# A change to a kernel

A Trainium2 kernel in raw Bass. Each change is traced through the code before it is run; then its result is given, and at the end why.

## The inputs

From the reference program:

~~~python
kernel_name = 'mk_gnn_ffn_d4_gnn_r32_2f7deb'
~~~

The reference program's inputs, by name, type and shape:

~~~text
x: float32 [625, 256]
src: int32 [10000]
dst: int32 [10000]
edge_type_2: int32 [10000]
L0_gnn_W_l: float32 [256, 256]
L0_gnn_W_r: float32 [256, 256]
L0_gnn_b_r: float32 [256]
L0_ffn_ln1_w: float32 [256]
L0_ffn_ln2_w: float32 [256]
L0_ffn_wq: float32 [256, 256]
L0_ffn_wk: float32 [128, 256]
L0_ffn_wv: float32 [128, 256]
L0_ffn_wo: float32 [256, 256]
L0_ffn_router_w: float32 [8, 256]
L0_ffn_w1: float32 [8, 682, 256]
L0_ffn_w2: float32 [8, 256, 682]
L0_ffn_w3: float32 [8, 682, 256]
L1_gnn_W_rel: float32 [2, 256, 256]
L1_gnn_b_rel: float32 [2, 256]
L1_gnn_W_ih: float32 [1024, 256]
L1_gnn_b_ih: float32 [1024]
L1_gnn_b_hh: float32 [1024]
L1_gnn_W1: float32 [128, 256]
L1_gnn_b1: float32 [128]
L1_gnn_W2: float32 [128, 128]
L1_gnn_b2: float32 [128]
L1_gnn_W3: float32 [256, 128]
L1_gnn_b3: float32 [256]
L1_ffn_gamma: float32 [256]
L1_ffn_beta: float32 [256]
L1_ffn_Wr: float32 [256, 8]
L1_ffn_br: float32 [8]
L1_ffn_W1: float32 [8, 256, 512]
L1_ffn_b1: float32 [8, 512]
L1_ffn_W2: float32 [8, 512, 256]
L1_ffn_b2: float32 [8, 256]
L2_gnn_W_u: float32 [8, 256]
L2_gnn_b_u: float32 [8]
L2_gnn_W_v: float32 [8, 256]
L2_ffn_router_w: float32 [8, 256]
L2_ffn_w1: float32 [8, 256, 256]
L2_ffn_b1: float32 [8, 256]
L2_ffn_w2: float32 [8, 256, 256]
L2_ffn_b2: float32 [8, 256]
L3_gnn_dWl1: float32 [3, 256, 256]
L3_gnn_dWr1: float32 [3, 256, 256]
L3_gnn_db1: float32 [3, 256]
L3_gnn_dWl2: float32 [3, 256, 256]
L3_gnn_dWr2: float32 [3, 256, 256]
L3_gnn_db2: float32 [3, 256]
L3_gnn_pool_w: float32 [3, 256]
L3_gnn_uWl1: float32 [2, 256, 256]
L3_gnn_uWr1: float32 [2, 256, 256]
L3_gnn_ub1: float32 [2, 256]
L3_gnn_uWl2: float32 [2, 256, 256]
L3_gnn_uWr2: float32 [2, 256, 256]
L3_gnn_ub2: float32 [2, 256]
L3_ffn_W1: float32 [256, 1024]
L3_ffn_b1: float32 [1024]
L3_ffn_Wg: float32 [1024, 8]
L3_ffn_bg: float32 [8]
L3_ffn_Wd: float32 [8, 1024, 256]
L3_ffn_bd: float32 [8, 256]
~~~

## The kernel

This version passes the check below. Parts that the changes do not touch are left out, as marked.

~~~python
from contextlib import ExitStack
import numpy as np
import concourse.bass as bass
from concourse import mybir
F32 = mybir.dt.float32
BF16 = mybir.dt.bfloat16
F16 = mybir.dt.float16
I32 = mybir.dt.int32
ALU = mybir.AluOpType
ACT = mybir.ActivationFunctionType
AX = mybir.AxisListType
N = 625
D = 256
E = 10000
TP = 125
NT = N // TP
KD = D // 128
NX = 8
# ... lines 19 to 30 left out
NEG = -1.0e30
NORMS = 12
def tiles(n):
    return [(t, t * TP, min(TP, n - t * TP)) for t in range(-(-n // TP))]
class Fields:
    def __init__(self, *fields):
        self.at, self.size = {}, 0
# ... lines 38 to 43 left out
CONST = Fields(("ident", 128), ("ones", 128), ("iota", 626), ("cos", NT * 64), ("sin", NT * 64),
# ... lines 45 to 48 left out
COLS = Fields(("ln1_w", KD), ("ln2_w", KD), ("b_rel", 2 * KD), ("b_ih", 6), ("b_hh", 6), ("g_b1", 1), ("g_b2", 1),
# ... lines 50 to 53 left out
WG = Fields(*[(f"d{m}{k}_{i}", KD * D) for i in range(3) for k in (1, 2) for m in "lr"],
            *[(f"u{m}{k}_{i}", KD * D) for i in range(2) for k in (1, 2) for m in "lr"])
SLOT0 = KD * (2 * FULL0 + TAIL0) + M0 * D
def build(nc, io, out):
    with ExitStack() as ctx:
        def sb(name, shape, dt=F32):
            return ctx.enter_context(nc.sbuf_tensor(name, shape, dt))
        def sem(name):
            return ctx.enter_context(nc.semaphore(name))
# ... lines 63 to 76 left out
        ST = sb("ST", [128, KD, N])
        AT = sb("AT", [TP, NT, N])
        MB = sb("MB", [128, NT * N])
        arena = sb("arena", [128, max(2 * NT * N, WG.size)])
        ring = sb("ring", [128, 2, SLOT0])
        HT = sb("HT", [128, 8 * N])
        col = sb("col", [TP, 256])
        gate = sb("gate", [TP, 6, NT, NX])
# ... lines 85 to 90 left out
        inside_ready, ranges_ready = sem("inside_ready"), sem("ranges_ready")
        power = sb("power", [TP, NT])
        scratch = sb("scratch", [TP, 2 * NT * NX * NX])
        power_set, cell_in, tanh_in, tanh_in_read, tanh_out = (
            sem(x) for x in ("power_set", "cell_in", "tanh_in", "tanh_in_read", "tanh_out"))
        A0T = arena[0:TP, 0:NT * N].rearrange("p (t n) -> p t n", t=NT)
        A1T = arena[0:TP, NT * N:2 * NT * N].rearrange("p (t n) -> p t n", t=NT)
        AR = (A0T, A1T)
        PS = ctx.enter_context(nc.psum_tensor("PS", [128, 8, 512], F32))
        PF = PS[:, :, :].rearrange("p b n -> p (b n)")
        ident = CONST(const, "ident")
# ... lines 102 to 104 left out
        const_in, w0_in, x_in, edges_in, small_in, gnn3_in, w1_3_in = (
            sem(n) for n in ("const_in", "w0_in", "x_in", "edges_in", "small_in", "gnn3_in", "w1_3_in"))
        slot_in = [sem(f"slot_in{b}") for b in range(2)]
        out_done = sem("out_done")
        act_full, act_free = sem("act_full"), sem("act_free")
        dve_full, dve_free = sem("dve_full"), sem("dve_free")
        chain = sem("chain")
        onehots, edge_mm = sem("onehots"), sem("edge_mm")
        adj_full, adj_copied, adj_copied_act = sem("adj_full"), sem("adj_copied"), sem("adj_copied_act")
        var_ready, rstd_ready = sem("var_ready"), sem("rstd_ready")
        xn_ready = sem("xn_ready")
        gnn_weights_used = sem("gnn_weights_used")
        layer_done = sem("layer_done")
        zeros_ready, at_ready, rope_ready = sem("zeros_ready"), sem("at_ready"), sem("rope_ready")
        root_full = sem("root_full")
        root_ready = sem("root_ready")
        scores_full, nmax_ready, probs_ready = sem("scores_full"), sem("nmax_ready"), sem("probs_ready")
        pt_full, pt_copied, y_out_full, y_taken = (sem(x) for x in ("pt_full", "pt_copied", "y_out_full", "y_taken"))
        logit_ready, exp_ready, comb_ready = sem("logit_ready"), sem("exp_ready"), sem("comb_ready")
        hid_full, hid_free, y_full, y_used = ({L: sem(f"{x}{L}") for L in range(4)}
                                              for x in ("hid_full", "hid_free", "y_full", "y_used"))
# ... lines 126 to 134 stand in the diff
            size = int(np.prod(shape))
            v = tensor[0:parts, at:at + size]
            if len(shape) == 2:
                v = v.rearrange("p (a b) -> p a b", a=shape[0])
            if len(shape) == 3:
                v = v.rearrange("p (a b c) -> p a b c", a=shape[0], b=shape[1])
            return v
        gate64 = view(scratch, 0, TP, 2, NT, NX * NX)
        nodes = view(MB, 0, TP, 3 * ET).bitcast(I32).rearrange("p (a e) -> p a e", a=3)
        nodef = view(MB, 3 * ET, TP, 3, ET)
        iota16 = view(MB, 6 * ET, TP, 313).bitcast(F16)
        src_hot = HT[0:TP, 0:GE * 313].bitcast(BF16).rearrange("p (q n) -> p q n", q=GE)
        dst_hot = HT[0:TP, GE * 313:GE * (313 + TP)].bitcast(BF16).rearrange("p (q n) -> p q n", q=GE)
        inside = view(HT, 2000, TP, NT, ET)
        local = view(HT, 2400, TP, NT, ET)
        work = HT[0:1, 2800:2800 + 3 * NT * NG + 4 * NT]
        qkT = view(HT, 0, 128, 3, N)
        probs = view(HT, 3 * N, TP, 2, N)
        pT = view(HT, 5 * N, TP, 2, NT, TP)
        qk = view(MB, 0, TP, NT, 384)
        vv = view(MB, NT * 384, TP, NT, 128)
        rope = view(ROOT[:, :, :].rearrange("p t n -> p (t n)"), 0, TP, 2, 384)
        attn = XWE
        msg = (XWE, ROOT)
# ... lines 159 to 170 stand in the diff
        XL = {1: view(MB, 0, TP, 3, D), 2: view(MB, 768, TP, 2, D), 3: view(MB, 1280, TP, 1, D)}
        XLT = {1: view(MB, 1536, 128, KD, 313), 2: view(MB, 2162, 128, KD, 157)}
        SKIP = {0: view(ring[:, 0, :], 8 * D, TP, NT, D), 1: view(ring[:, 1, :], 8 * D, TP, 3, D)}
        PT = view(HT, 0, TP, NT, 313)
        BM = view(HT, NT * 313, TP, NT, 313)
        ADJ = {1: view(HT, 2 * NT * 313, TP, 3, 313), 2: view(HT, (2 * NT + 3) * 313, TP, 2, 157)}
        silu_flat = silu[:, :, :].rearrange("p a n -> p (a n)")
        diag = view(silu_flat, 0, TP, NT, TP)
# ... lines 179 to 189 stand in the diff
            n = {"a": 0, "v": 0, "xn": 0}
            def act_bank():
                if n["a"] >= 4:
                    pe.wait_ge(act_free, n["a"] - 3)
                n["a"] += 1
                return (n["a"] - 1) % 4
            def dve_bank():
                if n["v"] >= 4:
                    pe.wait_ge(dve_free, n["v"] - 3)
                n["v"] += 1
                return 4 + (n["v"] - 1) % 4
            def emptied():
                pe.wait_ge(act_free, n["a"])
                pe.wait_ge(dve_free, n["v"])
            def transposes(src, rows_=N, wait=True):
                ts = tiles(rows_)
                for part in (ts[:4], ts[4:]):
                    if not part:
                        continue
                    banks = dve_bank(), act_bank()
                    for t, c0, c in part:
# ... lines 211 to 213 left out
                        mm = [pe.transpose(PS[:, banks[k], c0 - part[0][1]:c0 - part[0][1] + c],
                                           src[0:c, t, k * 128:(k + 1) * 128], ident[0:c, 0:c]) for k in range(KD)]
                    mm[0].then_inc(dve_full, 1)
                    mm[1].then_inc(act_full, 1)
            def row(name):
                return ROWS(rows, name, 1) if name in ROWS.at else ROWS3(rows3, name, 1)
# ... lines 220 to 222 left out
            def sage_projected(src_t, wl, rows_):
                for t, c0, c in tiles(rows_):
                    bank = dve_bank()
# ... lines 226 to 228 left out
                    mm.then_inc(dve_full, 1)
# ... lines 230 to 234 left out
            def sage_sums(adj, rows_, adj_tiles=False):
                ts = tiles(rows_)
                pe.wait_ge(dve_free, n["v"])
                for t, c0, c in ts:
# ... lines 239 to 244 left out
                    mm.then_inc(dve_full, 1)
            def sage(src_t, adj, wl, wr_, bias, rows_):
                sage_projected(src_t, wl, rows_)
                for t, c0, c in tiles(rows_):
                    root_tile(act_bank(), src_t, wr_, bias, c0, c).then_inc(act_full, 1)
                sage_sums(adj, rows_)
            def logits(src_t, w, kk):
# ... lines 252 to 256 left out
                mm.then_inc(dve_full, 1)
            def logits_turned(src_t, w, kk):
# ... lines 259 to 265 left out
                pe.wait_ge(act_free, n["a"])
                for t, c0, c in tiles(N):
                    mm = pe.transpose(PS[0:TP, bank, t * NX:(t + 1) * NX], combT[:, c0:c0 + c], ident[0:NX, 0:NX])
                mm.then_inc(dve_full, 1)
            def bias2(which):
# ... lines 271 to 277 left out
                pe.wait_ge(act_free, n["a"])
                pe.wait_ge(y_used[which], 5 + NX * NT)
                for t in range(NT):
                    bank = dve_bank()
                    pe.matmul(PS[0:TP, bank, 0:D], combT[:, t * TP:(t + 1) * TP], b2s[:, (which - 1) * D:which * D],
                              start=True, stop=True).then_inc(dve_full, 1)
# ... lines 284 to 293 left out
            def edges():
# ... lines 295 to 299 left out
                mm.then_inc(dve_full, 4)
# ... lines 301 to 338 left out
            def layer0_attention():
# ... lines 340 to 342 left out
                for t, c0, c in tiles(N):
# ... lines 344 to 347 left out
                    mm.then_inc(dve_full, 1)
                for t, c0, c in tiles(N):
# ... lines 350 to 354 left out
                    mm.then_inc(dve_full, 1)
                emptied()
                steps = [(h, t) for h in range(4) for t in range(NT)]
                def scores(n_):
                    h, t = steps[n_]
                    p0, blk, base, keys = 64 * (h // 2), h % 2, (n_ % 2) * 2, (t + 1) * TP
                    if n_ >= 2:
                        pe.wait_ge(probs_ready, n_ - 1)
# ... lines 363 to 375 left out
                def turn(n_):
                    h, t = steps[n_]
                    q, pt = n_ % 2, 4 + 2 * (n_ % 2)
                    pe.wait_ge(probs_ready, n_ + 1)
                    if n_ >= 2:
                        pe.wait_ge(pt_copied, n_ - 1)
                        pe.wait_ge(y_taken, n_ - 1)
                    for kb in range(t + 1):
                        at = pt * 512 + kb * 128
                        mm = pe.transpose(PF[0:TP, at:at + TP], probs[:, q, kb * TP:(kb + 1) * TP],
                                          ident[0:TP, 0:TP])
                    mm.then_inc(pt_full, 1)
                def output(n_):
                    h, t = steps[n_]
                    q, pt = n_ % 2, 4 + 2 * (n_ % 2)
                    pe.wait_ge(pt_copied, n_ + 1)
                    for kb in range(t + 1):
                        mm = pe.matmul(PS[0:TP, pt + 1, 256:320], pT[:, q, kb, :],
                                       vv[:, kb, (h // 2) * 64:(h // 2 + 1) * 64],
                                       start=(kb == 0), stop=(kb == t))
                    mm.then_inc(y_out_full, 1)
# ... lines 397 to 404 left out
                pe.wait_ge(y_taken, len(steps))
# ... lines 406 to 408 left out
                for t, c0, c in tiles(N):
# ... lines 410 to 413 left out
                    mm.then_inc(dve_full, 1)
# ... lines 415 to 471 left out
            def layer1_gnn():
# ... lines 473 to 475 left out
                for r in range(2):
                    feature_major(w_rel[:, r], KD, KD, XT)
                    pe.wait_ge(act_free, n["a"])
                    for t, c0, c in tiles(N):
# ... lines 480 to 483 left out
                        bias_row(bank, c, D, "l1_b_rel", off=r * D).then_inc(dve_full, 1)
# ... lines 485 to 494 left out
                pe.wait_ge(act_free, n["a"])
                pe.sem_inc(gnn_weights_used, 1)
                feature_major(wv(w1, W1, "w_ih", KD), KD, 6, ST)
                pe.wait_ge(cell_ready, 2)
                feature_major(wv(w1, W1, "w1", KD), KD, 1, XT)
                pe.wait_ge(act_free, n["a"])
                feature_major(wv(w1, W1, "w2", 1), 1, 1, ST[:, 0:1, :])
                pe.wait_ge(act_free, n["a"])
                for t, c0, c in tiles(N):
                    bank = dve_bank()
                    pe.matmul(PS[0:c, bank, 0:D], ST[:, 1, c0:c0 + c], W1(w1, "w3"), start=True, stop=False)
                    bias_row(bank, c, D, "l1_b3").then_inc(dve_full, 1)
                emptied()
                pe.sem_inc(gnn_weights_used, 1)
# ... lines 509 to 514 left out
            def layer2_gnn():
                for d in range(NT):
                    for part in (range(4), range(4, 5)):
                        bank = act_bank()
                        for s in part:
                            mm = pe.transpose(PS[0:TP, bank, (s - part[0]) * TP:(s - part[0] + 1) * TP],
                                              AT[:, s, d * TP:(d + 1) * TP], ident[0:TP, 0:TP])
                        mm.then_inc(act_full, 1)
                transposes(XN)
                emptied()
                for c0, c in HALVES:
                    bank = act_bank()
                    for k in range(KD):
                        mm = pe.matmul(PS[0:NX, bank, 0:c], wv(wr, WR, "wu", KD)[:, k, :], XT[:, k, c0:c0 + c],
# ... lines 529 to 590 stand in the diff
                logits(XT, wv(wr, WR, "l2", KD), KD)
                moe(2, 2, KD * D)
                bias2(2)
            def gw(name):
                return wv(arena, WG, name, KD)
            def layer3_gnn():
                pe.wait_ge(gnn3_in, 32)
                for i in range(3):
                    rows_, kept = LEVELS[i], LEVELS[i + 1]
                    ts, ks = tiles(rows_), tiles(kept)
                    xin, xt = (XN, XT) if i == 0 else (XL[i], XLT[i])
                    adj = AT if i == 0 else ADJ[i]
# ... lines 603 to 607 left out
                    sage(ST, adj, gw(f"dl2_{i}"), gw(f"dr2_{i}"), f"l3_db2_{i}", rows_)
# ... lines 609 to 613 left out
                    for part in (ts[:4], ts[4:]):
                        if not part:
                            continue
                        bank = dve_bank()
# ... lines 618 to 620 left out
                        mm.then_inc(dve_full, 1)
                    pe.wait_ge(perm_ready, i + 1)
                    for kt, k0, kc in ks:
                        bank = dve_bank()
# ... lines 625 to 627 left out
                        mm.then_inc(dve_full, 1)
                    if i < 2:
# ... lines 630 to 635 left out
                        pe.wait_ge(act_free, n["a"])
# ... lines 637 to 645 left out
                for i in (1, 0):
# ... lines 647 to 657 left out
                    def combine(wl, wr_, bias, other):
                        for t, c0, c in ts:
# ... lines 660 to 667 left out
                            bias_row(bank, c, D, bias).then_inc(dve_full, 1)
                    pe.wait_ge(cmt_cleared, 1)
                    running_mean(src, small)
                    for t, c0, c in ts:
                        if c0 < small:
# ... lines 673 to 676 left out
                            mm.then_inc(dve_full, 1)
# ... lines 678 to 697 left out
            pe.sem_inc(edge_mm, GE * NG + GE)
# ... lines 699 to 709 left out
        def _(dve):
            n = {"v": 0, "chain": 0, "root": 0, "norm": 0}
            def link(ins):
                n["chain"] += 1
                ins.then_inc(chain, 1)
                dve.wait_ge(chain, n["chain"])
            def taken(ins):
                ins.then_inc(dve_free, 1)
            def bank():
                n["v"] += 1
                dve.wait_ge(dve_full, n["v"])
                return 4 + (n["v"] - 1) % 4
            def own_banks():
                dve.wait_ge(dve_free, n["v"])
            def rstd(power_base):
                n["norm"] += 1
                power_base.then_inc(var_ready, 1)
                dve.wait_ge(rstd_ready, n["norm"])
            def turned(pt):
                return PF[0:TP, pt * 512:pt * 512 + NT * 128].rearrange("p (k n) -> p k n", k=NT)[:, :, 0:TP]
# ... lines 730 to 772 left out
            def take_transposes(dst, rows_=N, scale=None, bias=None):
                ts = tiles(rows_)
                for part in (ts[:4], ts[4:]):
                    if not part:
                        continue
                    c0, c1 = part[0][1], part[-1][1] + part[-1][2]
# ... lines 779 to 790 left out
            def sage(rows_, level, first, finish):
                ts = tiles(rows_)
                rd = 80 + 8 * level
                for t, c0, c in ts:
# ... lines 795 to 800 left out
                    ins = dve.scalar_tensor_tensor(ROOT[0:c, t, :], PS[0:c, b, 0:D], col[0:c, rd + t:rd + t + 1],
# ... lines 802 to 815 left out
            def gating(L):
# ... lines 817 to 823 left out
                dve.sem_inc(y_used[L], 5)
                if L == 0:
                    dve.sem_inc(hid_free[0], 2)
                link(dve.tensor_reduce(s5[0], lg, AX.X, ALU.max))
                dve.tensor_tensor(ev, lg, wide(s5[0]), ALU.subtract).then_inc(logit_ready, 1)
# ... lines 829 to 843 left out
                top = 0.5 if L == 3 else 1.5
# ... lines 845 to 855 left out
                dve.sem_inc(comb_ready, 1)
# ... lines 857 to 871 left out
            def edges():
                dve.sem_inc(onehots, GE * NG)
# ... lines 874 to 893 left out
                for d in range(NT):
                    ins = dve.scalar_tensor_tensor(local[:, d, :], nodef[:, 2, :], float(TP), local[:, d, :],
                                                   ALU.mult, ALU.add)
                link(ins)
                for d in range(NT):
                    ins = dve.scalar_tensor_tensor(local[:, d, :], local[:, d, :], 1.0, inside[:, d, :],
# ... lines 900 to 902 left out
                dve.wait_ge(dve_full, 4)
# ... lines 904 to 946 left out
                for d in range(NT):
                    cut = slice(d * TP, (d + 1) * TP)
                    dve.tensor_tensor(AT[:, :, cut], A0T[:, :, cut], A1T[:, :, cut], ALU.add).then_inc(at_ready, 1)
# ... lines 950 to 954 left out
            def layer0_attention():
# ... lines 956 to 960 left out
                for t in range(NT):
# ... lines 962 to 964 left out
                    r1 = rope[:, 1, :].rearrange("p (h n) -> p h n", h=6)
# ... lines 966 to 972 left out
                    dve.sem_inc(rope_ready, 1)
# ... lines 974 to 977 left out
                steps = [(h, t) for h in range(4) for t in range(NT)]
# ... lines 979 to 991 left out
                def take_turned(s):
                    h, t = steps[s]
                    q, pt = s % 2, 4 + 2 * (s % 2)
# ... lines 995 to 997 left out
                    dve.tensor_copy(pT[:, q, 0:t + 1, :], turned(pt)[:, 0:t + 1, :]).then_inc(pt_copied, 1)
                def take_output(s):
                    h, t = steps[s]
                    q, pt = s % 2, 4 + 2 * (s % 2)
# ... lines 1002 to 1040 left out
            def layer1_gnn():
                layer_norm(X, XN, True)
                link(dve.tensor_tensor(bsum[:, :], COLS(cols, "b_ih"), COLS(cols, "b_hh"), ALU.add))
                dve.sem_inc(bsum_ready, 1)
                take_transposes(XT)
                for r in range(2):
                    for t in range(NT):
                        b = bank()
                        taken(dve.tensor_scalar(msg[r][:, t, 0:D], PS[0:TP, b, 0:D], 0.0, None, ALU.max))
# ... lines 1050 to 1056 left out
            def layer1_moe():
# ... lines 1058 to 1060 left out
                take_transposes(XT, scale=COLS(cols, "gamma"), bias=COLS(cols, "beta"))
# ... lines 1062 to 1064 left out
            def layer2_gnn():
                layer_norm(X, XN, True, measured=True)
                take_transposes(XT)
                xh = XH.rearrange("p t (h c) -> p t h c", h=NX)
                own_norm()
                for t in range(NT):
                    dve.tensor_copy(xh[:, t, :, 0:32], XN[:, t, :].rearrange("p (c h) -> p h c", h=NX))
                    ins = dve.memset(xh[:, t, :, 32:33], 1.0)
                link(ins)
# ... lines 1074 to 1113 stand in the diff
                    link(dve.reciprocal(rden, den))
                    dve.tensor_tensor(o, y[:, :, 0:32], rden.unsqueeze(2).broadcast_to([TP, NT, 32]),
                                      ALU.mult).then_inc(gat_taken, 1)
# ... lines 1117 to 1139 stand in the diff
                gating(2)
                link(dve.tensor_tensor(X[:, :, :], X[:, :, :], XN[:, :, :], ALU.add))
                for i in range(3):
                    pw = poolw[:, i * D:(i + 1) * D]
                    ins = dve.tensor_tensor_reduce(XWE[:, i, 0:D], pw, pw, 1.0, 0.0, ALU.mult, ALU.add, wn[:, i:i + 1])
                link(ins)
                dve.tensor_copy(col[:, 3:NT], wn[:, 0:1].broadcast_to([TP, NT - 3]))
                rstd(dve.tensor_copy(col[:, 0:3], wn))
# ... lines 1148 to 1150 left out
            def tanh_scores(s, level):
# ... lines 1152 to 1154 left out
                dve.tensor_scalar(mask, big, 4.0, None, ALU.is_lt).then_inc(tanh_in_read, 1)
# ... lines 1156 to 1166 left out
            def layer3_gnn():
# ... lines 1168 to 1171 left out
                for i in range(3):
                    rows_, kept = LEVELS[i], LEVELS[i + 1]
                    ts, ks = tiles(rows_), tiles(kept)
# ... lines 1175 to 1195 left out
                    for part in (ts[:4], ts[4:]):
                        if part:
                            c0, c1 = part[0][1], part[-1][1] + part[-1][2]
# ... lines 1199 to 1211 left out
                    for t, c0, c in ts:
                        ins = dve.tensor_tensor(rank[0:c, t:t + 1], rank[0:c, t:t + 1], tie[0][0:c, t:t + 1], ALU.add)
                    link(ins)
                    for t, c0, c in ts:
                        ins = dve.tensor_tensor(rank[0:c, t:t + 1], rank[0:c, t:t + 1], tie[1][0:c, t:t + 1], ALU.add)
# ... lines 1217 to 1221 left out
                    for kt, k0, kc in ks:
# ... lines 1223 to 1225 left out
                        if i < 2:
                            dve.sem_inc(xn_ready, 1)
                dve.memset(CMT, 0.0).then_inc(cmt_cleared, 1)
                dve.wait_ge(skip_ready, NT + 3)
                for i in (1, 0):
# ... lines 1231 to 1239 left out
                    if i:
# ... lines 1241 to 1243 left out
                        dve.sem_inc(cmt_cleared, 1)
# ... lines 1245 to 1268 left out
            dve.sem_inc(layer_done, 1)
        @block.scalar
        def _(act):
            n = {"a": 0, "exp": 0}
            def bank():
                n["a"] += 1
                act.wait_ge(act_full, n["a"])
                return (n["a"] - 1) % 4
            def take_transposes(dst, rows_=N, scale=None, bias=None):
                ts = tiles(rows_)
                for part in (ts[:4], ts[4:]):
                    if not part:
                        continue
                    c0, c1 = part[0][1], part[-1][1] + part[-1][2]
                    b = bank()
                    act.activation(dst[:, 1, c0:c1], PS[:, b, 0:c1 - c0], ACT.Identity,
                                   scale=1.0 if scale is None else scale[:, 1:2],
                                   bias=0.0 if bias is None else bias[:, 1:2]).then_inc(act_free, 1)
            def take_root(rows_):
                for t, c0, c in tiles(rows_):
                    b = bank()
                    act.activation(ROOT[0:c, t, :], PS[0:c, b, 0:D], ACT.Copy).then_inc(act_free, 1)
                    act.wait_ge(act_free, n["a"])
                    act.sem_inc(root_ready, 1)
            def feature_major(m_blocks, func, dst, bias):
                for m in range(m_blocks):
                    for c0, c in HALVES:
                        b = bank()
                        act.activation(dst(m)[:, c0:c0 + c], PS[:, b, 0:c], func, bias=bias(m)).then_inc(act_free, 1)
            def take_logits(name):
                for c0, c in HALVES:
                    b = bank()
                    act.activation(combT[:, c0:c0 + c], PS[0:NX, b, 0:c], ACT.Identity,
                                   bias=COLS(cols, name, NX)).then_inc(act_free, 1)
            def gating(L):
                act.wait_ge(logit_ready, L + 1)
                act.activation(gate[:, 1], gate[:, 1], ACT.Exp).then_inc(exp_ready, 1)
            def edges():
                take_transposes(XT)
                for d in range(NT):
# ... lines 1309 to 1314 left out
                    act.activation(ROOT[:, d, :], PS[0:TP, 5 + d % 3, 0:D], ACT.Copy).then_inc(root_ready, 1)
            def layer0_attention():
# ... lines 1317 to 1319 left out
                for s in range(4 * NT):
# ... lines 1321 to 1325 left out
                    act.activation(probs[:, q, 0:keys], PF[0:TP, base * 512:base * 512 + keys], ACT.Exp,
                                   bias=nmx[:, q:q + 1], scale=0.125,
# ... lines 1328 to 1343 left out
            def layer1_gnn():
# ... lines 1345 to 1350 left out
                for m in range(6):
                    for c0, c in HALVES:
                        b = bank()
                        act.activation(lstm[:, m, c0:c0 + c], PS[:, b, 0:c], ACT.Tanh if m in (2, 3) else ACT.Sigmoid,
                                       bias=bsum[:, m:m + 1]).then_inc(act_free, 1)
                        act.wait_ge(act_free, n["a"])
                        act.sem_inc(gates_ready, 1)
# ... lines 1358 to 1360 left out
                feature_major(1, ACT.Relu, lambda m: ST[:, 0, :], lambda m: COLS(cols, "g_b1"))
                feature_major(1, ACT.Relu, lambda m: ST[:, 1, :], lambda m: COLS(cols, "g_b2"))
            def hidden(L, blocks, at):
                hid = HT[:, 0:blocks * N].rearrange("p (m n) -> p m n", m=blocks)
                act.sem_inc(hid_free[L], 4)
                with act.Fori(0, NX // 2) as i:
                    for b in range(2):
                        for half, (c0, c) in enumerate(HALVES):
                            for m in range(blocks):
                                ch = (b * 2 + half) * blocks + m
                                act.wait_ge(hid_full[L], i * (4 * blocks) + (ch + 1))
                                act.activation(hid[:, m, c0:c0 + c], PS[:, ch % 4, 0:c], ACT.Gelu,
                                               bias=ring[:, b, at + m:at + m + 1]).then_inc(hid_free[L], 1)
            def turn_comb():
                for c0, c in ((0, 500), (500, 125)):
                    b = bank()
                    act.activation(combT[:, c0:c0 + c], PS[0:NX, b, 0:c], ACT.Copy).then_inc(act_free, 1)
            def layer1_moe():
                take_transposes(XT, scale=COLS(cols, "gamma"), bias=COLS(cols, "beta"))
# ... lines 1380 to 1383 left out
            def layer2_gnn():
                for d in range(NT):
                    for c0, c in ((0, 500), (500, 125)):
                        b = bank()
                        act.activation(maskb[:, d, c0:c0 + c], PS[0:TP, b, 0:c], ACT.Relu, scale=NEG,
                                       bias=no_edge).then_inc(act_free, 1)
                take_transposes(XT)
                for c0, c in HALVES:
# ... lines 1392 to 1426 stand in the diff
                hidden(2, 2, KD * D + 2 * D)
                turn_comb()
            def layer3_gnn():
                for i in range(3):
                    rows_, kept = LEVELS[i], LEVELS[i + 1]
                    take_transposes(XT if i == 0 else XLT[i], rows_)
                    take_root(rows_)
                    take_transposes(ST, rows_)
# ... lines 1435 to 1438 left out
                    act.activation(col[:, 216:216 + NT], col[:, 216:216 + NT], ACT.Exp,
                                   scale=-2.0).then_inc(tanh_out, 1)
                    if i < 2:
                        for t, c0, c in tiles(rows_):
                            b = bank()
                            act.activation(SKIP[i][0:c, t, :], PS[0:c, b, 0:D], ACT.Copy).then_inc(act_free, 1)
                            act.wait_ge(act_free, n["a"])
                            act.sem_inc(skip_ready, 1)
                        for t, c0, c in tiles(rows_):
                            b = bank()
                            act.activation(BM[0:c, t, 0:kept], PS[0:c, b, 0:kept], ACT.Copy).then_inc(act_free, 1)
                        for kt, k0, kc in tiles(kept):
                            b = bank()
                            act.activation(ADJ[i + 1][0:kc, kt, :], PS[0:kc, b, 0:kept],
                                           ACT.Copy).then_inc(act_free, 1)
                small = LEVELS[3]
                for i in (1, 0):
                    for which in range(2):
                        for k in range(KD):
                            b = bank()
                            act.activation(CMT[:, k, 0:small], PS[:, b, 0:small], ACT.Copy).then_inc(act_free, 1)
                        if which == 0:
                            take_transposes(ST, LEVELS[i])
                    small = LEVELS[i]
            def layer3_moe():
                take_transposes(XT)
                hid = HT[:, :].rearrange("p (m n) -> p m n", m=8)
# ... lines 1466 to 1473 left out
            layer1_gnn()
            layer1_moe()
            layer2_gnn()
            layer2_moe()
            layer3_gnn()
            layer3_moe()
        @block.gpsimd
# ... lines 1481 to 1489 stand in the diff
            sp.dma_start(nodes[:, 0, :], io["src"]).then_inc(edges_in, 16)
            sp.dma_start(nodes[:, 1, :], io["dst"]).then_inc(edges_in, 16)
            sp.dma_start(nodes[:, 2, :], io["etype"]).then_inc(edges_in, 16)
            sp.dma_start(const[:, :], io["const"]).then_inc(const_in, 16)
            sp.dma_start(w0[:, 0:W0.size], io["w0"]).then_inc(w0_in, 16)
            sp.dma_start(rows[:, :], io["rows"]).then_inc(w0_in, 16)
            for dst, name in ((cols[:, :], "cols"), (w1[:, :], "w1"),
                              (wr[:, :], "wr"), (b2s[:, :], "b2s")):
                sp.dma_start(dst, io[name]).then_inc(small_in, 16)
            sp.dma_start(poolw[:, :], io["poolw"].broadcast_to([TP, 3 * D])).then_inc(small_in, 16)
            def experts(L, size):
                def load(e, b):
                    sp.dma_start(ring[:, b, 0:size],
# ... lines 1503 to 1514 left out
            sp.wait_ge(gnn_weights_used, 2)
            experts(2, KD * D + 2 * D + 2)
            sp.dma_start(arena[:, 0:WG.size], io["gnn3"]).then_inc(gnn3_in, 16)
# ... lines 1518 to 1523 left out
def constants():
    c = np.zeros((128, CONST.size), np.float32)
    def put(name, value):
        a, w = CONST.at[name]
# ... lines 1528 to 1612 left out
~~~

## The check

Each version is built for the chip and then run in the instruction-level simulator with its race detector on. The run must end, and the outputs must be finite and agree with the reference within bounds. A version can fail by a data race, a semaphore race, a deadlock, NaN or inf, wrong values, a read of memory that it has not written, or a refusal by the build. The simulator fills memory that was never written with NaN and refuses most reads of bytes that still belong to an earlier tile.

## Change 1, to the kernel above

~~~diff
--- before.py
+++ after.py
@@ -126,9 +126,14 @@
         silu_ready = sem("silu_ready")
         bsum_ready, gates_ready, cell_tanh, cell_ready = (
             sem(x) for x in ("bsum_ready", "gates_ready", "cell_tanh", "cell_ready"))
-        uT_ready, v_ready, u_full, raw_done, z02_done, z_done, gat_exp, gat_tr, gat_pt, gat_full, gat_taken, gat_sums, gat_turned = (
-            sem(x) for x in ("uT_ready", "v_ready", "u_full", "raw_done", "z02_done", "z_done", "gat_exp", "gat_tr",
-                             "gat_pt", "gat_full", "gat_taken", "gat_sums", "gat_turned"))
+        u02_ready, u_full, masked_done, rr_ready, rt_full, rt_copied, r1_full, r2_full = (
+            sem(x) for x in ("u02_ready", "u_full", "masked_done", "rr_ready", "rt_full", "rt_copied", "r1_full",
+                             "r2_full"))
+        low_ready, z_done, z_counted, gat_exp, gat_full, gat_sums, gat_turned, gat_taken = (
+            sem(x) for x in ("low_ready", "z_done", "z_counted", "gat_exp", "gat_full", "gat_sums", "gat_turned",
+                             "gat_taken"))
+        count_floor, count_log, log_count_ready = (
+            sem(x) for x in ("count_floor", "count_log", "log_count_ready"))
         skip_ready = sem("skip_ready")
         diag_ready, perm_ready, cmt_cleared = sem("diag_ready"), sem("perm_ready"), sem("cmt_cleared")
         def view(tensor, at, parts, *shape):
@@ -159,12 +164,16 @@
         lstm = view(HT, 0, 128, 6, N)
         uT = combT
         XH = view(HT, 0, TP, NT, NX * 33)
-        ex = view(HT, NT * NX * 33, TP, 2, N)
-        raw = [view(ring[:, b, :], 1100, TP, NT, N) for b in range(2)]
-        turned_h = [view(arena, b * NT * N, TP, NT, N) for b in range(2)]
+        RT = [view(HT, NT * NX * 33 + g * N, 8, N) for g in range(2)]
+        discard = ST[0:TP, :, :]
+        log_count = view(arena, 0, TP, NT, N)
+        not_edge = view(arena, NT * N, TP, NT, N)
+        weigh = ([view(ring[:, b, :], 1100, TP, NT, N) for b in range(2)]
+                 + [view(arena, j * NT * N, TP, NT, N) for j in (1, 2)])
         sums_t = ROOT[0:33, :, :].rearrange("p t n -> p (t n)")[:, 0:N]
-        zz = ST
-        vcol = gate[:, 0]
+        vcol, ucol, u02 = gate[:, 0], gate[:, 1], gate[:, 2]
+        umax = view(scratch, 480, TP, NX, NT)
+        RR = [view(scratch, 400 + g * 40, TP, NT, 2, 4) for g in range(2)]
         maskb = view(MB, 0, TP, NT, N)
         wn = col[:, 244:247]
         no_edge = col[:, 240:241]
@@ -179,11 +188,8 @@
         CMT = view(silu_flat, 0, 128, KD, 375)
         ST2 = view(MB, 0, 128, KD, N)
         scoreb = scratch[:, 0:N]
-        v02 = gate[:, 1]
         xt_of = {1: XT, 2: XT}
         slot_base = {0: 0, 1: 64, 2: 128, 3: 192}
-        def sums_bank(h):
-            return 0 if h == NX - 1 else 2
         block = ctx.enter_context(nc.Block())
         @block.tensor
         def _(pe):
@@ -529,62 +535,79 @@
                                        start=(k == 0), stop=(k == KD - 1))
                     mm.then_inc(act_full, 1)
                 logits(XT, wv(wr, WR, "wv", KD), KD)
+                bank = dve_bank()
+                pe.wait_ge(act_free, n["a"])
+                for t, c0, c in tiles(N):
+                    mm = pe.transpose(PS[0:TP, bank, t * NX:(t + 1) * NX], uT[:, c0:c0 + c], ident[0:NX, 0:NX])
+                mm.then_inc(dve_full, 1)
                 emptied()
-                steps = NX * NT
+                def spread(bank, rows_, j):
+                    for c0, c1 in ((0, 512), (512, N)):
+                        mm = pe.matmul(PF[0:TP, bank * 512 + c0:bank * 512 + c1],
+                                       ident[0:NX, j:j + 1].broadcast_to([NX, TP]), rows_[:, c0:c1],
+                                       start=True, stop=True)
+                    return mm
                 def u_rows(h):
+                    if h >= 2:
+                        pe.wait_ge(masked_done, (h - 1) * NT)
+                    spread(2 * (h % 2), uT, h).then_inc(u_full, 1)
+                def turn_r(g):
+                    pe.wait_ge(rr_ready, g + 1)
+                    rr = RR[g].rearrange("p t j h -> p t (j h)")
+                    for t in range(NT):
+                        mm = pe.transpose(PS[0:8, 6 + t // 4, (t % 4) * TP:(t % 4 + 1) * TP], rr[:, t, :],
+                                          ident[0:TP, 0:TP])
+                    mm.then_inc(rt_full, 1)
+                def r1_rows(h):
+                    pe.wait_ge(rt_copied, h // 4 + 1)
                     if h:
-                        pe.wait_ge(raw_done, h * NT)
-                    for c0, c1 in ((0, 512), (512, N)):
-                        mm = pe.matmul(PF[0:TP, c0:c1],
-                                       ident[0:NX, h:h + 1].broadcast_to([NX, TP]), uT[:, c0:c1],
-                                       start=True, stop=True)
-                    mm.then_inc(u_full, 1)
-                def turn(n_):
-                    q, pt = n_ % 2, 4 + 2 * (n_ % 2)
-                    pe.wait_ge(gat_exp, n_ + 1)
-                    if n_ >= 2:
-                        pe.wait_ge(gat_pt, n_ - 1)
+                        pe.wait_ge(z_done, h * NT)
+                    else:
+                        pe.wait_ge(masked_done, (NX - 1) * NT)
+                    spread(0, RT[h // 4], h % 4).then_inc(r1_full, 1)
+                def r2_rows(h):
+                    pe.wait_ge(rt_copied, h // 4 + 1)
+                    if h:
+                        pe.wait_ge(low_ready, h * NT)
+                    spread(4, RT[h // 4], 4 + h % 4).then_inc(r2_full, 1)
+                def output(h):
+                    pe.wait_ge(gat_exp, h + 1)
+                    if h:
+                        pe.wait_ge(gat_sums, h)
                     for s in range(NT):
-                        at = pt * 512 + s * 128
-                        mm = pe.transpose(PF[0:TP, at:at + TP], ex[:, q, s * TP:(s + 1) * TP], ident[0:TP, 0:TP])
-                    mm.then_inc(gat_tr, 1)
-                def output(h, sources):
-                    if sources[0] == 0:
-                        pe.wait_ge(gat_pt, (h + 1) * NT)
-                        if h == NX - 1:
-                            pe.wait_ge(raw_done, NX * NT)
-                        elif h:
-                            pe.wait_ge(gat_taken, h)
-                    for s in sources:
                         for half, (c0, c) in enumerate(HALVES):
-                            mm = pe.matmul(PS[0:33, sums_bank(h) + half, 0:c], XH[:, s, h * 33:(h + 1) * 33],
-                                           turned_h[h % 2][:, s, c0:c0 + c], start=(s == 0), stop=(s == NT - 1))
-                    if sources[-1] == NT - 1:
-                        mm.then_inc(gat_full, 1)
+                            mm = pe.matmul(PS[0:33, 6 + half, 0:c], XH[:, s, h * 33:(h + 1) * 33],
+                                           weigh[h % 4][:, s, c0:c0 + c], start=(s == 0), stop=(s == NT - 1))
+                    mm.then_inc(gat_full, 1)
                 def turn_output(h):
                     pe.wait_ge(gat_sums, h + 1)
-                    if h == NX - 1:
-                        pe.wait_ge(gat_taken, h)
+                    if h < 2:
+                        pe.wait_ge(masked_done, NX * NT)
+                    else:
+                        pe.wait_ge(gat_taken, h - 1)
                     for t in range(NT):
-                        mm = pe.transpose(PS[0:TP, 2, 33 * t:33 * t + 33], sums_t[:, t * TP:(t + 1) * TP],
+                        mm = pe.transpose(PS[0:TP, 2 + h % 2, 33 * t:33 * t + 33], sums_t[:, t * TP:(t + 1) * TP],
                                           ident[0:33, 0:33])
                     mm.then_inc(gat_turned, 1)
-                u_rows(0)
-                for n_ in range(steps + 1):
-                    h, t = divmod(n_, NT)
-                    if t == 0 and h + 1 < NX:
-                        u_rows(h + 1)
-                    if n_ < steps:
-                        turn(n_)
-                    if h and t >= 2:
-                        output(h - 1, ((0,), (1, 2), (3,))[t - 2])
-                    if h >= 2 and t == 0:
-                        output(h - 2, (4,))
-                    if h >= 2 and t == 1:
-                        turn_output(h - 2)
-                output(NX - 1, range(NT))
-                turn_output(NX - 2)
-                turn_output(NX - 1)
+                for h in range(6):
+                    u_rows(h)
+                turn_r(0)
+                r2_rows(0)
+                u_rows(6)
+                r2_rows(1)
+                u_rows(7)
+                r1_rows(0)
+                turn_r(1)
+                pe.wait_ge(rt_copied, 2)
+                for s in range(NX + 2):
+                    if s + 1 < NX:
+                        r1_rows(s + 1)
+                    if s + 2 < NX:
+                        r2_rows(s + 2)
+                    if 1 <= s <= NX:
+                        output(s - 1)
+                    if s >= 2:
+                        turn_output(s - 2)
             def layer2_moe():
                 transposes(XN)
                 emptied()
@@ -1074,40 +1097,46 @@
                 b = bank()
                 taken(dve.tensor_copy(vcol, PS[0:TP, b, 0:NT * NX].rearrange("p (t e) -> p t e", t=NT)))
                 own_banks()
-                dve.tensor_scalar(v02, vcol, 0.2, None, ALU.mult).then_inc(v_ready, 1)
-                dve.wait_ge(v_ready, 1)
-                umax = [col[:, 168 + 8 * j:168 + 8 * j + NT] for j in range(2)]
-                emax = [col[:, 184 + 8 * j:184 + 8 * j + NT] for j in range(2)]
-                nm = [col[:, 200 + 8 * j:200 + 8 * j + NT] for j in range(2)]
+                b = bank()
+                taken(dve.tensor_copy(ucol, PS[0:TP, b, 0:NT * NX].rearrange("p (t e) -> p t e", t=NT)))
+                own_banks()
+                dve.tensor_scalar(u02, ucol, 0.2, None, ALU.mult).then_inc(u02_ready, 1)
                 den = col[:, 216:216 + NT]
                 rden = col[:, 224:224 + NT]
                 out_h = scratch[:, 0:NT * 32]
-                def masked(h, t):
-                    if t == 0:
-                        dve.wait_ge(u_full, h + 1)
-                    dve.tensor_tensor_reduce(raw[h % 2][:, t, :], PF[0:TP, 0:N], maskb[:, t, :],
-                                             1.0, -3.0e38, ALU.subtract, ALU.max,
-                                             umax[h % 2][:, t:t + 1]).then_inc(raw_done, 1)
-                def target_max(h):
-                    j = h % 2
-                    dve.wait_ge(raw_done, (h + 1) * NT)
-                    link(dve.tensor_tensor(emax[j], umax[j], vcol[:, :, h], ALU.add))
-                    link(dve.scalar_tensor_tensor(nm[j], emax[j], 0.2, emax[j], ALU.mult, ALU.max))
-                    link(dve.tensor_scalar(nm[j], nm[j], -1.0, None, ALU.mult))
-                def leaky(s):
-                    h, t = divmod(s, NT)
-                    dve.wait_ge(z02_done, s + 1)
-                    dve.scalar_tensor_tensor(zz[0:TP, s % 2, :], raw[h % 2][:, t, :], vcol[:, t, h:h + 1],
-                                             zz[0:TP, s % 2, :], ALU.add, ALU.max).then_inc(z_done, 1)
-                def count_edges(s):
-                    h, t, pt = s // NT, s % NT, 4 + 2 * (s % 2)
-                    dve.wait_ge(gat_tr, s + 1)
-                    if h >= 2:
-                        dve.wait_ge(gat_full, h - 1)
-                    dve.tensor_tensor(turned_h[h % 2][:, :, t * TP:(t + 1) * TP], turned(pt),
-                                      AT[:, :, t * TP:(t + 1) * TP], ALU.mult).then_inc(gat_pt, 1)
+                emax = view(scratch, 520, TP, 4, NT)
+                top = view(scratch, 540, TP, 4, NT)
+                def masked(h):
+                    dve.wait_ge(u_full, h + 1)
+                    at = 1024 * (h % 2)
+                    for t in range(NT):
+                        if h * NT + t >= 2:
+                            dve.wait_ge(masked_done, h * NT + t - 1)
+                        dve.tensor_tensor_reduce(discard[:, (h * NT + t) % 2, :], PF[0:TP, at:at + N], maskb[:, t, :],
+                                                 1.0, -3.0e38, ALU.subtract, ALU.max,
+                                                 umax[:, h, t:t + 1]).then_inc(masked_done, 1)
+                def target_max(g):
+                    v = vcol[:, :, 4 * g:4 * g + 4].rearrange("p t h -> p h t")
+                    r1, r2 = (RR[g][:, :, j, :].rearrange("p t h -> p h t") for j in range(2))
+                    dve.wait_ge(masked_done, (4 * g + 4) * NT)
+                    link(dve.tensor_tensor(emax, umax[:, 4 * g:4 * g + 4, :], v, ALU.add))
+                    link(dve.scalar_tensor_tensor(top, emax, 0.2, emax, ALU.mult, ALU.max))
+                    link(dve.tensor_tensor(r1, v, top, ALU.subtract))
+                    link(dve.scalar_tensor_tensor(r2, v, 0.2, top, ALU.mult, ALU.subtract))
+                    dve.sem_inc(rr_ready, 1)
+                def leaky(h):
+                    w = weigh[h % 4]
+                    dve.wait_ge(r1_full, h + 1)
+                    for t in range(NT):
+                        dve.wait_ge(low_ready, h * NT + t + 1)
+                        dve.scalar_tensor_tensor(w[:, t, :], PF[0:TP, 0:N], ucol[:, t, h:h + 1], w[:, t, :],
+                                                 ALU.add, ALU.max).then_inc(z_done, 1)
+                def count_edges(h):
+                    w = weigh[h % 4]
+                    dve.wait_ge(z_done, (h + 1) * NT)
+                    dve.tensor_tensor(w, w, log_count, ALU.add).then_inc(z_counted, 1)
                 def normalise(h):
-                    y = PS[0:TP, 2, 0:NT * 33].rearrange("p (t c) -> p t c", t=NT)
+                    y = PS[0:TP, 2 + h % 2, 0:NT * 33].rearrange("p (t c) -> p t c", t=NT)
                     o = out_h.rearrange("p (t c) -> p t c", t=NT)
                     dve.wait_ge(gat_turned, h + 1)
                     link(dve.tensor_scalar(den, y[:, :, 32], 1e-30, None, ALU.max))
@@ -1117,23 +1146,21 @@
                     dve.wait_ge(gat_taken, h + 1)
                     xs = X[:, :, :].rearrange("p t (c h) -> p h t c", h=NX)[:, h]
                     link(dve.tensor_tensor(xs, xs, o, ALU.add))
-                for t in range(NT):
-                    masked(0, t)
+                for h in range(4):
+                    masked(h)
                 target_max(0)
-                for s in range(NX * NT + NT + 3):
-                    h, t = divmod(s, NT)
-                    if s < NX * NT:
+                for h in range(4, NX):
+                    masked(h)
+                target_max(1)
+                for s in range(NX + 3):
+                    if s < NX:
                         leaky(s)
-                    if 1 <= s <= NX * NT:
-                        count_edges(s - 1)
-                    if h >= 2 and t == 2:
-                        normalise(h - 2)
-                    if h + 1 < NX:
-                        if t:
-                            masked(h + 1, t - 1)
-                        if t == NT - 1:
-                            masked(h + 1, t)
-                            target_max(h + 1)
+                    if s == 0:
+                        dve.wait_ge(log_count_ready, 2)
+                    if s < NX:
+                        count_edges(s)
+                    if s >= 3:
+                        normalise(s - 3)
             def layer2_moe():
                 layer_norm(X, XN, True)
                 take_transposes(XT)
@@ -1392,35 +1419,39 @@
                     b = bank()
                     act.activation(uT[:, c0:c0 + c], PS[0:NX, b, 0:c], ACT.Identity,
                                    bias=COLS(cols, "b_u", NX)).then_inc(act_free, 1)
-                act.wait_ge(v_ready, 1)
-                def scaled(s):
-                    h, t = divmod(s, NT)
-                    act.wait_ge(raw_done, s + 1)
-                    if s >= 2:
-                        act.wait_ge(gat_exp, s - 1)
-                    act.activation(zz[0:TP, s % 2, :], raw[h % 2][:, t, :], ACT.Identity, scale=0.2,
-                                   bias=v02[:, t, h:h + 1]).then_inc(z02_done, 1)
+                act.wait_ge(u02_ready, 1)
+                def take_r(g):
+                    act.wait_ge(rt_full, g + 1)
+                    act.activation(RT[g][:, 0:500], PS[0:8, 6, 0:500], ACT.Copy)
+                    act.activation(RT[g][:, 500:N], PS[0:8, 7, 0:TP], ACT.Copy).then_inc(rt_copied, 1)
+                def low(h):
+                    act.wait_ge(r2_full, h + 1)
+                    if h >= 4:
+                        act.wait_ge(gat_full, h - 3)
+                    for t in range(NT):
+                        act.activation(weigh[h % 4][:, t, :], PF[0:TP, 2048:2048 + N], ACT.Identity,
+                                       bias=u02[:, t, h:h + 1]).then_inc(low_ready, 1)
                 def take_sums(h):
                     act.wait_ge(gat_full, h + 1)
                     if h:
                         act.wait_ge(gat_turned, h)
                     for half, (c0, c) in enumerate(HALVES):
-                        ins = act.activation(sums_t[:, c0:c0 + c], PS[0:33, sums_bank(h) + half, 0:c], ACT.Copy)
+                        ins = act.activation(sums_t[:, c0:c0 + c], PS[0:33, 6 + half, 0:c], ACT.Copy)
                     ins.then_inc(gat_sums, 1)
-                scaled(0)
-                for s in range(NX * NT):
-                    h, t = divmod(s, NT)
-                    if s + 1 < NX * NT:
-                        scaled(s + 1)
-                    if h >= 2 and t == 1:
-                        take_sums(h - 2)
-                    act.wait_ge(z_done, s + 1)
+                act.wait_ge(count_floor, 1)
+                act.activation(log_count, log_count, ACT.Ln).then_inc(count_log, 1)
+                take_r(0)
+                low(0)
+                low(1)
+                take_r(1)
+                for s in range(NX + 2):
+                    if s < NX:
+                        act.wait_ge(z_counted, s + 1)
+                        act.activation(weigh[s % 4], weigh[s % 4], ACT.Exp).then_inc(gat_exp, 1)
                     if s >= 2:
-                        act.wait_ge(gat_tr, s - 1)
-                    act.activation(ex[:, s % 2, :], zz[0:TP, s % 2, :], ACT.Exp,
-                                   bias=col[:, 200 + 8 * (h % 2) + t:201 + 8 * (h % 2) + t]).then_inc(gat_exp, 1)
-                for h in (NX - 2, NX - 1):
-                    take_sums(h)
+                        take_sums(s - 2)
+                    if s + 2 < NX:
+                        low(s + 2)
             def layer2_moe():
                 take_transposes(XT)
                 gating(2)
@@ -1481,9 +1512,20 @@
         def _(pool):
             pool.memset(power[:, :], -0.5).then_inc(power_set, 1)
             pool.wait_ge(power_set, 1)
-            for j in range(NORMS):
+            def rstd(j):
                 pool.wait_ge(var_ready, j + 1)
                 pool.tensor_tensor(col[:, 8:8 + NT], col[:, 0:NT], power[:, :], ALU.pow).then_inc(rstd_ready, 1)
+            for j in range(7):
+                rstd(j)
+            pool.wait_ge(gnn_weights_used, 1)
+            pool.tensor_scalar(log_count, AT[:, :, :], 1.0, None, ALU.max).then_inc(count_floor, 1)
+            pool.tensor_scalar(not_edge, AT[:, :, :], 0.5, NEG, ALU.is_lt, ALU.mult).then_inc(log_count_ready, 1)
+            rstd(7)
+            pool.wait_ge(count_log, 1)
+            pool.wait_ge(log_count_ready, 1)
+            pool.tensor_tensor(log_count, log_count, not_edge, ALU.add).then_inc(log_count_ready, 1)
+            for j in range(8, NORMS):
+                rstd(j)
         @block.sync
         def _(sp):
             sp.dma_start(X[:, :, :], io["x"]).then_inc(x_in, 16)
~~~

### Trace

1. The diff, hunk by hunk.
 - Semaphores: 13 old names go and 19 new ones come.
 - Views: `RT` in HT; `discard` on ST; `log_count`, `not_edge`, `weigh[2:4]` in arena; `weigh[0:2]` in ring; `ucol`, `u02` in gate; `umax`, `RR` in scratch.
 - `v02` and `sums_bank` are deleted.
 - PE: a turn of uT into a DVE bank, then `u_rows` (banks 0-3), `turn_r` (6-7), `r1_rows` (0-1), `r2_rows` (4-5), `output` (6-7), `turn_output` (2-3).
 - DVE: `masked`, `target_max`, `leaky`, `count_edges`, and a new `normalise` bank.
 - ACT: Ln, `take_r`, `low`, in-place Exp.
 - Pool: three ops on AT and arena, placed between the `rstd` calls.

2. Space and overlap. WG.size = 12·512 + 8·512 = 10240 words. `log_count` is 0..3125, `not_edge` 3125..6250, `weigh[2]` 3125..6250, `weigh[3]` 6250..9375, so all fit. `RT` ends at 1320 + 1250 = 2570 of HT's 5000, after XH's 1320. Scratch: `out_h` 0..160, `RR` 400..480, `umax` 480..520, `emax` 520..540, `top` 540..560, of 640. All are disjoint except `not_edge` with `weigh[2]`.

3. Can ACT's `low(2)` overwrite `not_edge` while Pool still reads it? `low(2)` is issued at ACT s=0, after `act.wait_ge(z_counted, 1)`. That count comes from `count_edges(0)`, behind `dve.wait_ge(log_count_ready, 2)`, whose second increment is Pool's add itself. The overlap is closed.

4. `log_count_ready`: the `not_edge` op makes it 1. Pool waits for 1 and for `count_log`, then the add makes it 2. Both increments come from Pool, and the second is issued after the first is seen, so no wait can be met by a different increment. The wait also covers the Q7 cores, which the Trainium skill's GPSIMD page says program order does not synchronise.

5. Does Pool's write to arena hit A0T/A1T in use? Pool waits `gnn_weights_used` 1, which PE raises in layer 1 after `pe.wait_ge(act_free, n["a"])`. The relation sums feed ST, which the next call consumes. Lines 485 to 494 are left out, so the exact matmuls are not visible. The printed order (msg, then the wait, then `w_ih` on ST) puts the wait after them. AT itself is only read from there on.

6. Pool order and hang. `rstd(0..6)`, the two floor ops, `rstd(7)`, then `count_log`. ACT's Ln follows `u02_ready`, so the norms up to layer 2's GNN must all have index at most 7, and `rstd(7)` must not be layer 2 MoE's. Norms visible after layer2_gnn: the MoE `layer_norm`, the `wn` `rstd`, then presumably one each in layer 3 GNN and MoE, indices 8 to 11. That matches NORMS = 12 with 8 before. Some bodies are left out, so this agrees without being fully proved.

7. The turn of uT. PE waits `act_free` before reading uT. `logits` and the turn each raise `dve_full` once, and DVE takes `bank()` twice with `taken`, `vcol` then `ucol`. `emptied()` then waits for both copies before banks 0-7 are reused.

8. `u_rows`/`masked`. `u_rows(2)` waits `masked_done` 5 = head 0 done; `u_rows(7)` waits 30 = head 5 done. Banks `2*(h%2)` match `at = 1024*(h%2)`. The discard write k waits for k-1 completions, so op k-2 is finished: k=2 waits 1, k=39 waits 38. `target_max(0)` waits 20 and `target_max(1)` 40. Every later step is linked, and `rr_ready` rises after the last link.

9. `turn_r`: five transposes of [125, 8], four in bank 6 (500 words), one in bank 7. `take_r` reads exactly these, and its increment is on the second copy; the skill's PSUM page gives ScalarE a strict FIFO. `turn_r(1)` is issued after `r2_rows` saw `rt_copied` 1, so bank 6-7 readers are done. Rows of RT are (j h), so `h % 4` is r1 and `4 + h % 4` is r2.

10. Start of the pipeline. PE: u0-u5, turn_r(0), r2(0), u6 (`masked_done` 25), r2(1) (`low_ready` 5), u7, r1(0) (`masked_done` 35, head 6 done, freeing banks 0-1), turn_r(1) (`rr_ready` 2). ACT: Ln, take_r(0), low(0), low(1), take_r(1). DVE: heads 0-3, target_max(0), heads 4-7, target_max(1), leaky(0). Is there a cycle? u6 and u7 are issued without needing target_max(1), and low(1) needs only r2(1). None appears.

11. Middle trip, s=3. PE: r1(4) needs `z_done` 20 (DVE leaky(3)); r2(5) needs `low_ready` 25 (ACT s=2's low(4)); output(2) needs `gat_exp` 3 and `gat_sums` 2; turn_output(1) needs `gat_sums` 2. ACT s=3: `z_counted` 4, take_sums(1) with `gat_full` 2 and `gat_turned` 1, then low(5) with `r2_full` 6 and `gat_full` 2. DVE: leaky(3) with `r1_full` 4 and `low_ready` 20, count, normalise(0) with `gat_turned` 1. Each comes from an earlier trip or earlier in the same one.

12. Last trips. PE s=8: output(7) needs `gat_sums` 7, from ACT s=8's take_sums(6), which needs `gat_full` 7 from PE s=7. PE s=9: turn_output(7) needs `gat_taken` 6, given by normalise(5) at DVE s=8. DVE ends with normalise(7) at s=10. It drains.

13. Slot reuse in `weigh`. `low(4)` waits `gat_full` 1, so output(0) has read slot 0. `output` cannot overwrite banks 6-7 before `gat_sums`. r2 waits all five `low` reads of banks 4-5, r1 all five `leaky` reads of banks 0-1. turn_output alternates banks 2-3, waits `masked_done` 40 for the first two and `gat_taken` h-1 after. No two engines share a bank unordered.

14. SP side. Expert loads of layer 2 reach 1026 words, below ring offset 1100. The arena load is queued behind `experts(2, ...)`; its waits are left out, but the eight loads share two slots, so its later ones should wait on layer 2 MoE.

15. Values. `weigh[source, s, target]` = max(r1+u, r2+0.2u) with r1 = v-top, r2 = 0.2v-top: leaky minus the target's maximum. Adding ln(count), or -1e30 off edges, gives count·exp. For a target with no edges, `emax` ≈ -1e30 and `top` ≈ -2e29, so z ≈ 2e29 and the sum is ≈ -8e29: exp gives 0, and `den` is floored at 1e-30. Nothing overflows. AT's layout is the one the old multiply used.

16. Operands. Pool touches only SBUF, and each DVE op has at most one PSUM input. A 512-column fp32 spread fills one bank, and its 113-column rest starts the next.

17. Forecast: every wait traced closes. The riskiest new access is `not_edge` under `weigh[2]`, closed by `dve.wait_ge(log_count_ready, 2)` ahead of `z_counted`. What remains is Pool's norm index of 7 and the unseen readers of arena in layer 1, a small chance of a hang or a race. The version is expected to pass.

Verdict before the run: it passes the check (chance of passing: 82 in 100).

### Result

The version passed the check. It also gave the right result on a Trainium2 chip.

## Why change 1 passed

A near version failed with a data race:

~~~text
RaceCondition: Single-core race (core 0)
WRITE(ring) without proper synchronization with prior op WRITE(ring) which is DVE instruction #801, but this WRITE is only synchronized with DVE instructions through #799.
Prior Instruction I-4641 : DVE TENSOR_TENSOR_REDUCE_SUB_MAX wait:S[u_full]>=1 out=[dt.float32@ring_set+5408:[[8616, 125], [1, 625]], dt.float32@scratch_set+480:[[640, 125], [1, 1]]] in=[dt.float32@PS_set:[[4096, 125], [1, 625]], dt.float32@MB_set:[[3125, 125], [1, 625]], -300000000000000000000000000000000000000, 1] isa_opcode=174 verify=True op_name=TENSOR_TENSOR_REDUCE_SUB_MAX rd1_en=True subdim=0 shape=CustomDveShape.TTSS imm2=0.0 row=2 perf_max=0 stateful=False 
[cut]
~~~

From that version to this one (the hunks that bear on the fault; 7 others are left out):

~~~diff
--- before.py
+++ after.py
@@ -164,6 +166,9 @@
         XH = view(HT, 0, TP, NT, NX * 33)
         RT = [view(HT, NT * NX * 33 + g * N, 8, N) for g in range(2)]
-        discard = view(ring[:, 1, :], 1100, TP, 2, N)
-        weigh = [view(arena, j * NT * N, TP, NT, N) for j in range(3)] + [view(ring[:, 0, :], 1100, TP, NT, N)]
+        discard = ST[0:TP, :, :]
+        log_count = view(arena, 0, TP, NT, N)
+        not_edge = view(arena, NT * N, TP, NT, N)
+        weigh = ([view(ring[:, b, :], 1100, TP, NT, N) for b in range(2)]
+                 + [view(arena, j * NT * N, TP, NT, N) for j in (1, 2)])
         sums_t = ROOT[0:33, :, :].rearrange("p t n -> p (t n)")[:, 0:N]
         vcol, ucol, u02 = gate[:, 0], gate[:, 1], gate[:, 2]
@@ -1106,5 +1111,7 @@
                     at = 1024 * (h % 2)
                     for t in range(NT):
-                        dve.tensor_tensor_reduce(discard[:, t % 2, :], PF[0:TP, at:at + N], maskb[:, t, :],
+                        if h * NT + t >= 2:
+                            dve.wait_ge(masked_done, h * NT + t - 1)
+                        dve.tensor_tensor_reduce(discard[:, (h * NT + t) % 2, :], PF[0:TP, at:at + N], maskb[:, t, :],
                                                  1.0, -3.0e38, ALU.subtract, ALU.max,
                                                  umax[:, h, t:t + 1]).then_inc(masked_done, 1)
~~~

The likeliest break was the throwaway output of `masked`. Forty reductions write `discard` through two slots, so op k overwrites what op k-2 wrote on the same engine. In this version `dve.wait_ge(masked_done, h * NT + t - 1)` precedes op k = h * NT + t and shows that op k-2 is complete: k=2 waits for 1, k=39 for 38. The index `(h * NT + t) % 2` keeps alternating across heads.

The near version had no such wait, and `t % 2` gave t=4 of one head and t=0 of the next the same slot. Its message names the earlier write: `ring_set+5408` is ring slot 1 at 1100 (4308 + 1100), `scratch_set+480` is `umax[:, 0, 0]`, and `wait:S[u_full]>=1` marks head 0, t=0. The second write is cut off; likely it is t=2 of head 0, into the same slot.

The deciding rule is the message's: a later write needs synchronization with the earlier one. The Trainium skill's VectorE page likewise denies that the DRAIN makes a same-engine read-after-write safe. Moving `discard` to ST alone would leave the same pair unordered (not run). The `not_edge`/`weigh[2]` overlap is separately closed by `dve.wait_ge(log_count_ready, 2)`.

The trace in hindsight. The forecast was right. Step 8 decided it: "op k-2 is finished: k=2 waits 1, k=39 waits 38" is the wait that the near version lacked. Step 17 instead ranks `not_edge` under `weigh[2]` as riskiest; that overlap is closed, but the near run failed on `discard`.

Step 1 is false: "13 old names go and 19 new ones come". Seven names stay (`u_full`, `z_done`, `gat_exp`, `gat_full`, `gat_sums`, `gat_turned`, `gat_taken`), so 6 go and 12 are new.

Steps 5, 6 and 14 rested on left-out lines: the layer 1 readers of arena, the norm count, and the waits before SP's arena load. The pass settles those doubts for the check.

To carry over. When an accumulating reduction's unwanted full output goes to a small rotating buffer, check that each write waits for completion of the earlier write to the same slot, on the same engine too, and that the slot index keeps rotating across the outer loop.
